# A change to a kernel

A Trainium2 kernel in Tile. Each change is traced through the code before it is run; then its result is given, and at the end why.

## The inputs

The reference program's inputs, by name, type and shape:

~~~text
x: float32 [32, 128, 128]
ctx_1024: float32 [32, 128, 128]
L0_attn_qn_w: float32 [128]
L0_attn_qn_b: float32 [128]
L0_attn_q_w: float32 [128, 128]
L0_attn_q_b: float32 [128]
L0_attn_kvn_w: float32 [128]
L0_attn_kvn_b: float32 [128]
L0_attn_kv_w: float32 [128, 256]
L0_attn_kv_b: float32 [256]
L0_attn_out_w: float32 [128, 128]
L0_attn_out_b: float32 [128]
L0_attn_ln_w: float32 [8]
L0_attn_ln_b: float32 [8]
L0_attn_rh_w: float32 [128, 1]
L0_attn_rh_b: float32 [1]
L0_xattn_w_kv: float32 [128, 2048]
L0_xattn_w_q: float32 [128, 1024]
L0_xattn_w_out1: float32 [1024, 128]
L0_xattn_w_out2: float32 [128, 128]
L0_xattn_gamma: float32 [128]
L0_ffn_router_weight: float32 [16, 128]
L0_ffn_e_bias: float32 [16]
L0_ffn_gate_w: float32 [16, 64, 128]
L0_ffn_up_w: float32 [16, 64, 128]
L0_ffn_down_w: float32 [16, 128, 64]
L0_ffn_sh_gate_w: float32 [128, 128]
L0_ffn_sh_up_w: float32 [128, 128]
L0_ffn_sh_down_w: float32 [128, 128]
L1_attn_w_qkv: float32 [384, 128]
L1_attn_w_out: float32 [128, 128]
L1_attn_sorf_signs: float32 [16, 4, 3, 64]
L1_attn_sorf_scales: float32 [16, 4, 64]
L1_xattn_w_q: float32 [128, 128]
L1_xattn_b_q: float32 [128]
L1_xattn_w_k: float32 [128, 128]
L1_xattn_b_k: float32 [128]
L1_xattn_w_v: float32 [128, 128]
L1_xattn_b_v: float32 [128]
L1_xattn_w_o: float32 [128, 128]
L1_xattn_b_o: float32 [128]
L1_ffn_gate_w: float32 [16, 128]
L1_ffn_expert_bias: float32 [16]
L1_ffn_w1: float32 [16, 128, 128]
L1_ffn_w2: float32 [16, 128, 128]
L1_ffn_w3: float32 [16, 128, 128]
L1_ffn_sw1: float32 [128, 128]
L1_ffn_sw2: float32 [128, 128]
L1_ffn_sw3: float32 [128, 128]
~~~

## The kernel

This version passes the check below. Parts that the changes do not touch are left out, as marked.

~~~python
from contextlib import ExitStack
import numpy as np
import concourse.bass as bass
import concourse.tile as tile
from concourse import mybir
from concourse._compat import with_exitstack
F32 = mybir.dt.float32
I32 = mybir.dt.int32
AF = mybir.ActivationFunctionType
ALU = mybir.AluOpType
AX = mybir.AxisListType
B, S, D = 32, 128, 128
T = B * S
GB = 4
GT = GB * S
NG = T // GT
NH, HD = 16, 8
XC, XD = 8, 64
E = 16
BIG = 1e30
def _constants():
    p = np.arange(128)
# ... lines 23 to 28 left out
    head = (p[:, None] // HD) == np.arange(NH)[None, :]
# ... lines 30 to 42 left out
    scale = np.power(f4(10.0), np.linspace(0.0, mel, 4, dtype=f4) / f4(2595.0)) - f4(1.0)
# ... lines 44 to 54 left out
def _swap(w):
    return w.reshape(*w.shape[:-1], -1, 2)[..., ::-1].reshape(w.shape)
def _layout(i):
    col = lambda v: np.asarray(v).reshape(128, 1)
    rows = lambda v, n: np.broadcast_to(np.asarray(v).reshape(1, -1), (128, n))
# ... lines 60 to 67 left out
    return {
        "par": {
# ... lines 70 to 77 left out
            "ln_w": col(np.tile(i["L0_attn_ln_w"], NH)),
            "ln_b": col(np.tile(i["L0_attn_ln_b"], NH)),
# ... lines 80 to 129 left out
def _spans(pieces):
    out, at = {}, 0
    for k, v in pieces.items():
        out[k] = (at, at + v.shape[1])
        at += v.shape[1]
    return out
class _Pieces:
    def __init__(self, tile_, spans):
        self.tile, self.spans = tile_, spans
    def __getitem__(self, name):
        a, b = self.spans[name]
        return self.tile[:, a:b]
@with_exitstack
def tile_decoder(ctx: ExitStack, tc: tile.TileContext, ins, spans, out: bass.AP, n_layers: int = 6):
    nc = tc.nc
    res = ctx.enter_context(tc.tile_pool(name="res", bufs=1))
    st = ctx.enter_context(tc.tile_pool(name="st", bufs=4))
    psum = ctx.enter_context(tc.tile_pool(name="psum", bufs=1, space=bass.MemoryType.PSUM))
    def sm(shape, name):
        return psum.tile(shape, F32, name=name, tag="sm", bufs=3)
    def sc(shape, name):
        return psum.tile(shape, F32, name=name, tag="sc", bufs=5)
    mm = nc.tensor.matmul
    def load(name, eng):
        n = ins[name].shape[1]
        t = res.tile([128, n], F32, name="in_" + name)
        eng.dma_start(out=t, in_=ins[name])
        return _Pieces(t, spans[name])
    x = [res.tile([128, GT], F32, name=f"x{g}") for g in range(NG)]
    cx = [res.tile([128, GT], F32, name=f"ctx{g}") for g in range(NG)]
    def load_groups(tiles, src, eng):
        for g in range(NG):
            eng.dma_start(out=tiles[g], in_=src[:, bass.ts(g, GT)])
    K = load("const", nc.sync)
    W0A = load("w0a", nc.scalar)
    P = load("par", nc.scalar)
    load_groups(x, ins["x"], nc.sync)
    W0X = load("w0x", nc.sync)
    load_groups(cx, ins["ctx"], nc.sync)
    W0F = load("w0f", nc.sync)
    W1A = load("w1a", nc.sync)
    W1X = load("w1x", nc.sync)
    W1F = load("w1f", nc.sync)
    ident = K["ident"]
    ones = res.tile([128, 128], F32, name="ones")
    nc.vector.memset(ones, 1.0)
    mean128 = res.tile([128, 1], F32, name="mean128")
    nc.vector.memset(mean128, 1.0 / 128)
    phi_bias = res.tile([128, 1], F32, name="phi_bias")
    nc.vector.memset(phi_bias, float(-0.5 * np.log(32.0)))
    def ring(n, shape, name, fill):
        tiles = [res.tile(shape, F32, name=f"{name}{k}") for k in range(n)]
        for t in tiles:
            fill(t)
        turn = [0]
        def take():
            turn[0] += 1
            return tiles[turn[0] % n]
        return take
    def ones_last(t):
        w = t.shape[-1]
        nc.gpsimd.memset(t[:, :, w - 1 : w], 1.0)
    v9 = ring(4, [128, NH, HD + 1], "v9_", ones_last)
    v65 = ring(2, [128, 2 * XC, XD + 1], "v65_", ones_last)
    m32 = ring(3, [128, 4, 32], "m32_", lambda t: nc.gpsimd.memset(t, 0.0))
    m64 = ring(3, [128, 2, 64], "m64_", lambda t: nc.gpsimd.memset(t, 0.0))
    def rsqrt(dst, src):
        n = src.shape[1]
        t = st.tile([128, n], F32, name=f"newton{n}")
        nc.vector.tensor_scalar(t.bitcast(I32), src.bitcast(I32), 1, None, ALU.logical_shift_right)
        nc.vector.tensor_scalar(dst.bitcast(I32), t.bitcast(I32), -1.0, float(0x5F3759DF), ALU.mult, ALU.add)
        for _ in range(3):
            nc.vector.scalar_tensor_tensor(t, dst, -0.5, dst, ALU.mult, ALU.mult)
            nc.vector.tensor_tensor(t, t, src, ALU.mult)
            nc.vector.scalar_tensor_tensor(dst, t, 1.5, dst, ALU.add, ALU.mult)
    def spread(r, nb, name):
        p = sm([128, nb * S], name)
        for b in range(nb):
            mm(p[:, bass.ts(b, S)], lhsT=r[:, b : b + 1].to_broadcast([128, 128]), rhs=ident, start=True, stop=True)
        return p
    def centered(wk, src):
        pc = sm([128, GT], "pc")
        mm(pc, lhsT=K["center"], rhs=src, start=True, stop=True)
        xc = wk.tile([128, GT], F32, name="xc", bufs=2)
        nc.scalar.copy(xc, pc)
        sq = wk.tile([128, GT], F32, name="sq", bufs=2)
        nc.scalar.activation(sq, pc, AF.Square)
        return xc, sq
    def variance(sq, nb, eps, extra=0):
        pv = sm([128, nb + extra], "pv")
        for b in range(nb):
            mm(pv[:, b : b + 1], lhsT=sq[:, bass.ts(b, S)], rhs=mean128, start=True, stop=True)
        ve = st.tile([128, nb], F32, name=f"ve{nb}")
        nc.vector.tensor_scalar(ve, pv[:, 0:nb], eps, None, ALU.add)
        return pv, ve
    def layernorm(wk, src, dst):
        xc, sq = centered(wk, src)
        _, ve = variance(sq, GB, 1e-5)
        r = st.tile([128, GB], F32, name="r")
        rsqrt(r, ve)
        pr = spread(r, GB, "pr")
        nc.vector.tensor_tensor(dst, xc, pr, ALU.mult)
    def four(ap):
        return ap.rearrange("p (b s) -> p b s", b=GB)
    def rep(ap, n, at):
        ap = ap.unsqueeze(at)
        shape = list(ap.shape)
        shape[at] = n
        return ap.to_broadcast(shape)
    def unnormalised(wk, po, n, width, name):
        rec = st.tile([128, n], F32, name="rec" + name)
        nc.vector.reciprocal(rec, po[:, :, width])
        a = wk.tile([128, n, width], F32, name="a" + name, bufs=3)
        nc.vector.tensor_tensor(a, po[:, :, 0:width], rep(rec, width, 2), ALU.mult)
        return a
    def attention8(wk, q, k, qb, kb, v, b, scale, bv, aT):
        tok = bass.ts(b, S)
        m = m32()
        for c in range(4):
            rows = slice(32 * c, 32 * c + 32)
            ps = sc([128, 4, S], "smax")
            mm(ps, lhsT=q[rows, tok], rhs=kb[rows, :, tok], start=True, stop=True)
            nc.vector.tensor_reduce(m[:, c, 0:4], ps, AX.X, ALU.max, negate=True)
        pm = sm([128, S], "pm")
        nc.tensor.transpose(pm, m.rearrange("p c r -> p (c r)"), ident)
        mb = wk.tile([128, 4, S], F32, name="mb", bufs=2)
        nc.vector.tensor_tensor(mb, rep(pm, 4, 1), rep(K["r_in_32"], S, 2), ALU.mult)
        po = sm([128, NH, HD + 1], "po")
        for c in range(4):
            rows = slice(32 * c, 32 * c + 32)
            ps = sc([128, 4, S], "scores")
            mm(ps, lhsT=ones[rows, :], rhs=mb[rows], start=True, stop=False)
            mm(ps, lhsT=k[rows, tok], rhs=qb[rows, :, tok], start=False, stop=True)
            e = wk.tile([128, 4, S], F32, name="e", bufs=4)
            nc.scalar.activation(e, ps, AF.Exp, scale=scale)
            for j in range(4):
                h = 4 * c + j
                mm(po[:, h, :], lhsT=e[:, j, :], rhs=v[:, h, :], start=True, stop=True)
        a = unnormalised(wk, po, NH, HD, "8")
        pt = sm([128, S], "pt")
        nc.tensor.transpose(pt, a.rearrange("p h d -> p (h d)"), ident)
        nc.scalar.activation(aT[:, tok], pt, AF.Identity, bias=bv)
    def values8(src, w, b):
        pv = sm([128, NH, HD], "pval")
        mm(pv, lhsT=src[:, bass.ts(b, S)], rhs=w, start=True, stop=True)
        v = v9()
        nc.vector.tensor_copy(v[:, :, 0:HD], pv)
        return v
    def add_projected(g, w, aT, bias):
        po = sm([128, GT], "proj")
        mm(po, lhsT=w, rhs=aT, start=True, stop=True)
        nc.vector.scalar_tensor_tensor(x[g], po, bias, x[g], ALU.add, ALU.add)
    def staggered(n, head, body):
        ready = head(0)
        for k in range(n):
            later = head(k + 1) if k + 1 < n else None
            body(k, ready)
            ready = later
    def l0_attn():
        wk = phase("l0a")
        scale = 1.0 / float(np.sqrt(HD))
        wf = wk.tile([128, 640], F32, name="wf", bufs=1)
        nc.vector.tensor_scalar(wf[:, 0:256], W0A.tile[:, 0:256], P["qn_w"], None, ALU.mult)
        nc.vector.tensor_scalar(wf[:, 256:640], W0A.tile[:, 256:640], P["kvn_w"], None, ALU.mult)
        pb = sm([128, 5], "pbias")
        for n in range(5):
            mm(
                pb[:, n : n + 1],
                lhsT=W0A.tile[:, bass.ts(n, 128)],
                rhs=P["qn_b"] if n < 2 else P["kvn_b"],
                start=True,
                stop=True,
            )
        bf = wk.tile([128, 5], F32, name="bf", bufs=1)
        nc.vector.tensor_tensor(bf, pb, P["bias5"], ALU.add)
        lnw4 = wk.tile([128, 4], F32, name="lnw4", bufs=1)
        nc.vector.tensor_scalar(lnw4, K["h_in_4"], P["ln_w"], None, ALU.mult)
        lnb4 = wk.tile([128, 4], F32, name="lnb4", bufs=1)
        nc.vector.tensor_scalar(lnb4, K["h_in_4"], P["ln_b"], None, ALU.mult)
        def head(g):
            xc, sq = centered(wk, x[g])
# ... lines 311 to 313 left out
            r1 = st.tile([128, GB], F32, name="r1")
            rsqrt(r1, ve)
            rad = st.tile([128, GB], F32, name="rad")
            nc.vector.tensor_tensor(rad, pv[:, GB:], r1, ALU.mult)
            nc.vector.tensor_scalar(rad, rad, P["rh_b"], 0.01, ALU.add, ALU.mult)
            nc.vector.tensor_scalar(rad, rad, 0.5, 2.0, ALU.max, ALU.min)
            rad2 = st.tile([128, GB], F32, name="rad2")
            nc.vector.tensor_tensor(rad2, rad, rad, ALU.mult)
            v2 = st.tile([128, GB], F32, name="v2")
# ... lines 323 to 325 left out
            r12 = st.tile([128, GB], F32, name="r12")
# ... lines 327 to 329 left out
            h = wk.tile([128, GT], F32, name="h", bufs=2)
            nc.vector.tensor_tensor(h, xc, pr, ALU.mult)
            heads = []
            for n, name in ((0, "q"), (2, "k")):
                t = []
                for s, table in ((n, "cos0"), (n + 1, "sin0")):
                    ps = sm([128, GT], "pqk")
                    mm(ps, lhsT=wf[:, bass.ts(s, 128)], rhs=h, start=True, stop=True)
                    y = wk.tile([128, GT], F32, name="rot" + table[:3], bufs=2)
# ... lines 339 to 346 left out
                yc = wk.tile([128, GT], F32, name="yc", bufs=2)
                nc.scalar.copy(yc, pc)
                ysq = wk.tile([128, GT], F32, name="sq", bufs=2)
                nc.scalar.activation(ysq, pc, AF.Square)
                p8 = sm([128, GB, NH], "p8")
                for b in range(GB):
                    mm(p8[:, b, :], lhsT=ysq[:, bass.ts(b, S)], rhs=K["mean8"], start=True, stop=True)
                f = st.tile([128, GB, NH], F32, name="f8")
                nc.vector.tensor_tensor(f, p8, rep(rad2, NH, 2), ALU.mult)
                nc.vector.tensor_scalar(f, f, 1e-5, None, ALU.add)
                f2 = st.tile([128, GB, NH], F32, name="f82")
                rsqrt(f2.rearrange("p b h -> p (b h)"), f.rearrange("p b h -> p (b h)"))
                nc.vector.tensor_tensor(f2, f2, rep(rad, NH, 2), ALU.mult)
                fx = wk.tile([128, GB * NH, HD], F32, name="fx", bufs=2)
                nc.scalar.copy(fx, rep(f2.rearrange("p b h -> p (b h)"), HD, 2))
                ps = sm([128, GT], "ps8")
                for b in range(GB):
                    mm(
                        ps[:, bass.ts(b, S)],
                        lhsT=fx[:, bass.ts(b, NH), :].rearrange("p h d -> p (h d)"),
                        rhs=ident,
                        start=True,
                        stop=True,
                    )
                nc.vector.tensor_tensor(yc, yc, ps, ALU.mult)
                plain = wk.tile([128, GT], F32, name=name, bufs=2)
                nc.vector.tensor_scalar(plain, yc, P["ln_w"], P["ln_b"], ALU.mult, ALU.add)
                by4 = wk.tile([128, 4, GT], F32, name=name + "b", bufs=2)
                for j in range(4):
                    w, c = lnw4[:, j : j + 1], lnb4[:, j : j + 1]
                    if j:
                        nc.scalar.activation(by4[:, j, :], yc, AF.Identity, bias=c, scale=w)
                    else:
                        nc.gpsimd.tensor_scalar(by4[:, j, :], yc, w, c, ALU.mult, ALU.add)
                heads += [plain, by4]
            return h, heads
        def body(g, made):
            h, (q, qb, k, kb) = made
            aT = wk.tile([128, GT], F32, name="aT", bufs=1)
            for b in range(GB):
                v = values8(h, wf[:, 512:640], b)
                attention8(wk, q, k, qb, kb, v, b, scale, bf[:, 4:5], aT)
            add_projected(g, W0A["o"], aT, P["out_b"])
        staggered(NG, head, body)
    def l0_xattn():
        wk = phase("l0x")
        scale = float(XD**-0.5)
        HB = 2
        HT = HB * S
        o2m = st.tile([128, 1], F32, name="o2m")
        nc.vector.tensor_reduce(o2m, W0X["o2"], AX.X, ALU.add)
        nc.vector.tensor_scalar(o2m, o2m, -1.0 / 128, None, ALU.mult)
        o2c = wk.tile([128, 128], F32, name="o2c", bufs=1)
        nc.vector.tensor_scalar(o2c, W0X["o2"], o2m, None, ALU.add)
        normed = {}
        def head(u):
            g, half = divmod(u, GB // HB)
            if half == 0:
                normed[g] = wk.tile([128, GT], F32, name="h", bufs=2)
                layernorm(wk, x[g], normed[g])
            cols = bass.ts(half, HT)
            qk = []
            for name, src in (("q", normed[g]), ("k", cx[g])):
                t = wk.tile([128, XC, HT], F32, name=name + "T", bufs=2)
                for c in range(0, XC, 2):
                    ps = sm([128, 2, HT], "pqk")
                    for d in range(2):
                        mm(
                            ps[:, d, :],
                            lhsT=W0X[name][:, bass.ts(c + d, 128)],
                            rhs=src[:, cols],
                            start=True,
                            stop=True,
                        )
                    if c % 4:
                        nc.vector.tensor_copy(t[:, c : c + 2, :], ps)
                    else:
                        nc.scalar.copy(t[:, c : c + 2, :], ps)
                qk.append(t)
            return qk
        def body(u, made):
            g, half = divmod(u, GB // HB)
            cols = bass.ts(half, HT)
            qT, kT = made
            aT = wk.tile([128, XC, HT], F32, name="aT", bufs=1)
            for b in range(HB):
                tok = bass.ts(b, S)
                v = v65()
                for n in range(2):
                    ps = sm([128, XC, XD], "pval")
                    mm(
                        ps,
                        lhsT=cx[g][:, half * HT + b * S : half * HT + (b + 1) * S],
                        rhs=W0X["v"][:, bass.ts(n, 512)],
                        start=True,
                        stop=True,
                    )
                    (nc.scalar.copy if n else nc.vector.tensor_copy)(v[:, bass.ts(n, XC), 0:XD], ps)
                m = m64()
                for n in range(2):
                    ps = [sc([128, 4, S], f"smax{r}") for r in range(2)]
                    for c in range(4):
                        for r in range(2):
                            rows = slice(64 * r, 64 * r + 64)
                            mm(
                                ps[r][:, c, :],
                                lhsT=qT[rows, 4 * n + c, tok],
                                rhs=kT[rows, 4 * n + c, tok],
                                start=True,
                                stop=True,
                            )
                    for r in range(2):
                        nc.vector.tensor_reduce(m[:, r, bass.ts(n, 4)], ps[r], AX.X, ALU.max, negate=True)
                pm = sm([128, S], "pm")
                nc.tensor.transpose(pm, m.rearrange("p r c -> p (r c)"), ident)
                mb = wk.tile([128, XC, S], F32, name="mb", bufs=2)
                nc.vector.tensor_tensor(mb, rep(pm, XC, 1), rep(K["r_in_64"], S, 2), ALU.mult)
                a = wk.tile([128, XC, 2, XD], F32, name="ax", bufs=2)
                for n in range(2):
                    ps = [sc([128, 4, S], f"scores{r}") for r in range(2)]
                    for r in range(2):
                        rows = slice(64 * r, 64 * r + 64)
                        mm(ps[r], lhsT=ones[rows, :], rhs=mb[rows, bass.ts(n, 4), :], start=True, stop=False)
                    for c in range(4):
                        for r in range(2):
                            rows = slice(64 * r, 64 * r + 64)
                            mm(
                                ps[r][:, c, :],
                                lhsT=kT[rows, 4 * n + c, tok],
                                rhs=qT[rows, 4 * n + c, tok],
                                start=False,
                                stop=(c == 3),
                            )
                    for r in range(2):
                        e = wk.tile([128, 4, S], F32, name="e", bufs=4)
                        nc.scalar.activation(e, ps[r], AF.Exp, scale=scale)
                        po = sm([128, 4, XD + 1], "po")
                        for c in range(4):
                            mm(
                                po[:, c, :],
                                lhsT=e[:, c, :],
                                rhs=v[:, 2 * (4 * n + c) + r, :],
                                start=True,
                                stop=True,
                            )
                        rec = st.tile([128, 4], F32, name="rec4")
                        nc.vector.reciprocal(rec, po[:, :, XD])
                        nc.vector.tensor_tensor(
                            a[:, bass.ts(n, 4), r, :], po[:, :, 0:XD], rep(rec, XD, 2), ALU.mult
                        )
                for n in range(2):
                    pt = sm([128, 4, S], "pt")
                    for c in range(4):
                        nc.tensor.transpose(
                            pt[:, c, :], a[:, 4 * n + c, :, :].rearrange("p r d -> p (r d)"), ident
                        )
                    nc.scalar.copy(aT[:, bass.ts(n, 4), tok], pt)
            po = sm([128, HT], "po1")
            for c in range(XC):
                mm(
                    po,
                    lhsT=W0X["o1"][:, bass.ts(c, 128)],
                    rhs=aT[:, c, :],
                    start=(c == 0),
                    stop=(c == XC - 1),
                )
            o1 = wk.tile([128, HT], F32, name="o1", bufs=2)
            nc.scalar.activation(o1, po, AF.Relu)
            pc = sm([128, HT], "po2")
            mm(pc, lhsT=o2c, rhs=o1, start=True, stop=True)
            yc = wk.tile([128, HT], F32, name="yc2", bufs=2)
            nc.scalar.copy(yc, pc)
            ysq = wk.tile([128, HT], F32, name="ysq2", bufs=2)
            nc.scalar.activation(ysq, pc, AF.Square)
            _, ve = variance(ysq, HB, 1e-5)
            r = st.tile([128, HB], F32, name="r2")
            rsqrt(r, ve)
            pr = spread(r, HB, "pr2")
            nc.vector.scalar_tensor_tensor(yc, yc, P["gamma"], pr, ALU.mult, ALU.mult)
            nc.vector.tensor_tensor(x[g][:, cols], x[g][:, cols], yc, ALU.add)
        staggered(NG * GB // HB, head, body)
    NBR = 8
    def pick(v, n, k, desc):
        m = v.shape[1]
        eq = st.tile([128, m, n], F32, name=f"eq{n}", bufs=2)
        top = st.tile([128, m], F32, name=f"top{n}", bufs=2)
        for _ in range(k):
            nc.vector.tensor_reduce(top, v, AX.X, ALU.max)
            nc.vector.tensor_tensor(eq, v, rep(top, n, 2), ALU.is_equal)
            nc.vector.tensor_tensor(eq, eq, rep(desc, m, 1), ALU.mult)
            nc.vector.tensor_reduce(top, eq, AX.X, ALU.max)
            nc.vector.tensor_tensor(eq, eq, rep(top, n, 2), ALU.is_equal)
            nc.vector.scalar_tensor_tensor(v, eq, -BIG, v, ALU.mult, ALU.add)
    def picked(v):
        nc.vector.tensor_scalar(v, v, -0.1 * BIG, None, ALU.is_lt)
    def route_groups(lg, wk):
        s = wk.tile([128, NBR, E], F32, name="s", bufs=2)
        nc.scalar.activation(s, lg, AF.Sigmoid)
        v = wk.tile([128, NBR, E], F32, name="v", bufs=2)
        nc.vector.tensor_tensor(v, s, rep(P["e_bias"], NBR, 1), ALU.add)
        v4 = v.rearrange("p b (q e) -> p (b q) e", e=4)
        pairs = wk.tile([128, NBR * 4, 6], F32, name="pairs", bufs=2)
        for d, at in ((1, 0), (2, 3), (3, 5)):
            w = 4 - d
            nc.vector.tensor_tensor(pairs[:, :, at : at + w], v4[:, :, 0:w], v4[:, :, d:4], ALU.add)
        gs = wk.tile([128, NBR, 4], F32, name="gs", bufs=2)
        nc.vector.tensor_reduce(gs.rearrange("p b q -> p (b q)"), pairs, AX.X, ALU.max)
        pick(gs, 4, 2, K["desc4"])
        picked(gs)
        nc.vector.tensor_tensor(v4, v4, rep(gs.rearrange("p b q -> p (b q)"), 4, 2), ALU.mult)
        pick(v, E, 4, K["desc16"])
        picked(v)
        nc.vector.tensor_tensor(v, v, s, ALU.mult)
        den = st.tile([128, NBR], F32, name="den")
# ... lines 561 to 563 left out
        comb = wk.tile([128, NBR, E], F32, name="comb", bufs=2)
        nc.vector.scalar_tensor_tensor(comb, v, 2.5, rep(den, E, 2), ALU.mult, ALU.mult)
        return comb
    def route_softmax(lg, wk):
        s = wk.tile([128, NBR, E], F32, name="s", bufs=2)
        nc.vector.tensor_copy(s, lg)
        v = wk.tile([128, NBR, E], F32, name="v", bufs=2)
# ... lines 571 to 575 left out
        top = st.tile([128, NBR], F32, name="rtop")
# ... lines 577 to 579 left out
        den = st.tile([128, NBR], F32, name="den")
        nc.vector.tensor_reduce(den, v, AX.X, ALU.add)
        nc.vector.reciprocal(den, den)
        comb = wk.tile([128, NBR, E], F32, name="comb", bufs=2)
        nc.vector.tensor_tensor(comb, v, rep(den, E, 2), ALU.mult)
        return comb
    def mixture(tag, W, route, per, last):
        wk = phase(tag)
        nch = E // per
        sel = wk.tile([E, E, 128 // per], F32, name="sel", bufs=1)
        nc.vector.tensor_copy(sel, rep(ident[0:E, 0:E], 128 // per, 2))
        sel = sel.rearrange("p e i -> p (e i)")
        hs = [wk.tile([128, GT], F32, name=f"hx{g}", bufs=1) for g in range(NG)]
        def head(n):
            lg = sm([128, NBR, E], "logits")
            for g in range(n * NBR // GB, (n + 1) * NBR // GB):
                layernorm(wk, x[g], hs[g])
                for b in range(GB):
                    mm(
                        lg[:, g * GB + b - n * NBR, :],
                        lhsT=hs[g][:, bass.ts(b, S)],
                        rhs=W["r"],
                        start=True,
                        stop=True,
                    )
            return route(lg, wk)
        def body(n, comb):
            for g in range(n * NBR // GB, (n + 1) * NBR // GB):
                experts(g, comb[:, bass.ts(g % (NBR // GB), GB), :])
        def experts(g, comb):
            pt = sm([E, GB, S], "pct")
            for b in range(GB):
                nc.tensor.transpose(pt[:, b, :], comb[:, b, :], ident)
            cT = wk.tile([E, GT], F32, name="cT", bufs=2)
            nc.scalar.copy(cT, pt.rearrange("p b s -> p (b s)"))
            y = sm([128, GT], "y")
            for c in range(nch + 1):
                if c < nch:
                    wg, wu, wd = (W[k][:, bass.ts(c, 128)] for k in "gud")
                else:
                    wg, wu, wd = W["sg"], W["su"], W["sd"]
                pg = sc([128, GT], "pg")
                mm(pg, lhsT=wg, rhs=hs[g], start=True, stop=True)
                pu = sc([128, GT], "pu")
                mm(pu, lhsT=wu, rhs=hs[g], start=True, stop=True)
                sg = wk.tile([128, GT], F32, name="sg", bufs=3)
                nc.scalar.activation(sg, pg, AF.Silu)
                nc.vector.tensor_tensor(sg, sg, pu, ALU.mult)
                if c < nch:
                    pb = sc([128, GT], "pcomb")
                    mm(
                        pb,
                        lhsT=sel[:, bass.ts(c, 128)],
                        rhs=cT,
                        start=True,
                        stop=True,
                    )
                    nc.vector.tensor_tensor(sg, sg, pb, ALU.mult)
                mm(y, lhsT=wd, rhs=sg, start=(c == 0), stop=(c == nch))
            nc.vector.tensor_tensor(x[g], x[g], y, ALU.add)
            if last:
                nc.sync.dma_start(out=out[:, bass.ts(g, GT)], in_=x[g])
        staggered(NG * GB // NBR, head, body)
    def l1_attn():
        wk = phase("l1a")
        NF = 32
        had = K["hadamard"][0:64, :]
        w1 = wk.tile([64, NH, HD], F32, name="fw1", bufs=1)
        nc.vector.tensor_tensor(w1, rep(P["s2"][0:64, :], HD, 2), rep(had[:, 0:HD], NH, 1), ALU.mult)
        p1 = sm([64, NH, HD], "fp1")
        mm(p1, lhsT=had, rhs=w1, start=True, stop=True)
        w2 = wk.tile([64, NH, HD], F32, name="fw2", bufs=1)
        nc.vector.tensor_tensor(w2, p1, rep(P["s3"][0:64, :], HD, 2), ALU.mult)
        p2 = sm([NF, NH, HD], "fp2")
        mm(p2, lhsT=had[:, 0:NF], rhs=w2, start=True, stop=True)
        w3 = wk.tile([NF, NH, HD], F32, name="fw3", bufs=1)
# ... lines 656 to 658 left out
        mh = wk.tile([128, NF], F32, name="mh", bufs=1)
        nc.vector.tensor_scalar(mh, p3, P["s1"], 1.0 / 4096, ALU.mult, ALU.mult)
        feat = wk.tile([128, NH, NF], F32, name="feat", bufs=1)
        nc.vector.tensor_tensor(feat, rep(mh, NH, 1), rep(K["head"], NF, 2), ALU.mult)
        nrm = wk.tile([128, NH, NF], F32, name="nrm", bufs=1)
        nc.vector.tensor_scalar(nrm, rep(K["head"], NF, 2), -0.5, None, ALU.mult)
        feat, nrm = (t.rearrange("p h f -> p (h f)") for t in (feat, nrm))
        def head(g):
            h = wk.tile([128, GT], F32, name="h", bufs=2)
            layernorm(wk, x[g], h)
            rot = []
            for name in "qk":
                t = []
                for w, table in ((name, "cos1"), (name + "s", "sin1")):
                    ps = sm([128, GT], "pqk")
                    mm(ps, lhsT=W1A[w], rhs=h, start=True, stop=True)
                    y = wk.tile([128, GT], F32, name="rot" + table[:3], bufs=2)
                    nc.vector.tensor_tensor(four(y), four(ps), rep(K[table], GB, 1), ALU.mult)
                    t.append(y)
                y = wk.tile([128, GT], F32, name="rot" + name, bufs=2)
                nc.gpsimd.tensor_tensor(y, t[0], t[1], ALU.add)
                y2 = wk.tile([128, GT], F32, name="rot2" + name, bufs=2)
                nc.scalar.activation(y2, y, AF.Square)
                rot += [y, y2]
            return h, rot
        def body(g, made):
            h, (q, q2, k, k2) = made
            qphi = wk.tile([128, 4, GT], F32, name="qphi", bufs=2)
            for c in range(4):
                ps = sc([128, GT], "pphi")
                mm(ps, lhsT=feat[:, bass.ts(c, 128)], rhs=q, start=True, stop=False)
                mm(ps, lhsT=nrm[:, bass.ts(c, 128)], rhs=q2, start=False, stop=True)
                nc.scalar.activation(qphi[:, c, :], ps, AF.Exp, bias=phi_bias)
            aT = wk.tile([128, GT], F32, name="aT", bufs=1)
            for b in range(GB):
                tok = bass.ts(b, S)
                v = values8(h, W1A["v"], b)
                ps = sc([128, 4, 128], "pkphi")
                mm(ps, lhsT=k[:, tok], rhs=feat, start=True, stop=False)
                mm(ps, lhsT=k2[:, tok], rhs=nrm, start=False, stop=True)
                kphi = wk.tile([128, 4, 128], F32, name="kphi", bufs=3)
                nc.scalar.activation(kphi, ps, AF.Exp, bias=phi_bias)
                pS = sm([128, 4, 4, HD + 1], "pS")
                for c in range(4):
                    mm(pS[:, c, :, :], lhsT=kphi[:, c, :], rhs=v[:, bass.ts(c, 4), :], start=True, stop=True)
                sb = wk.tile([128, 4, 4, HD + 1], F32, name="sb", bufs=3)
                nc.vector.tensor_tensor(sb, pS, rep(rep(K["q_of_32"], 4, 1), HD + 1, 3), ALU.mult)
                po = sm([128, NH, HD + 1], "po")
                for c in range(4):
                    mm(po[:, bass.ts(c, 4), :], lhsT=qphi[:, c, tok], rhs=sb[:, c, :, :], start=True, stop=True)
                den = st.tile([128, NH], F32, name="den16")
                nc.vector.tensor_scalar(den, po[:, :, HD], 1e-6, None, ALU.max)
                nc.vector.reciprocal(den, den)
                a = wk.tile([128, NH, HD], F32, name="a", bufs=3)
                nc.vector.tensor_tensor(a, po[:, :, 0:HD], rep(den, HD, 2), ALU.mult)
                pt = sm([128, S], "pt")
                nc.tensor.transpose(pt, a.rearrange("p h d -> p (h d)"), ident)
                nc.scalar.copy(aT[:, tok], pt)
            po = sm([128, GT], "proj")
            mm(po, lhsT=W1A["o"], rhs=aT, start=True, stop=True)
            nc.vector.tensor_tensor(x[g], x[g], po, ALU.add)
        staggered(NG, head, body)
    def l1_xattn():
        wk = phase("l1x")
        scale = 1.0 / float(np.sqrt(HD))
        def head(g):
            h = wk.tile([128, GT], F32, name="h", bufs=2)
            layernorm(wk, x[g], h)
            heads = []
            for name, src in (("q", h), ("k", cx[g])):
                ps = sm([128, GT], "pqk")
                mm(ps, lhsT=W1X[name], rhs=src, start=True, stop=True)
                plain = wk.tile([128, GT], F32, name=name, bufs=2)
                nc.scalar.activation(plain, ps, AF.Identity, bias=P["b_" + name])
                by4 = wk.tile([128, 4, GT], F32, name=name + "b", bufs=2)
                for j in range(4):
                    eng = nc.vector if j % 2 else nc.gpsimd
                    eng.tensor_scalar(by4[:, j, :], plain, K["h_in_4"][:, j : j + 1], None, ALU.mult)
                heads += [plain, by4]
            return heads
        def body(g, made):
            q, qb, k, kb = made
            aT = wk.tile([128, GT], F32, name="aT", bufs=1)
            for b in range(GB):
                v = values8(cx[g], W1X["v"], b)
                attention8(wk, q, k, qb, kb, v, b, scale, P["b_v"], aT)
            add_projected(g, W1X["o"], aT, P["b_o"])
        staggered(NG, head, body)
    phases = []
    def phase(name):
        return phases[-1].enter_context(tc.tile_pool(name=name, bufs=2, reuse_waits="tile"))
    layers = (
        l0_attn,
        l0_xattn,
        lambda: mixture("l0f", W0F, route_groups, 2, n_layers == 3),
        l1_attn,
        l1_xattn,
        lambda: mixture("l1f", W1F, route_softmax, 1, True),
    )
    for layer in layers[:n_layers]:
        with ExitStack() as stack:
            phases.append(stack)
            layer()
    if n_layers not in (3, 6):
        for g in range(NG):
            nc.sync.dma_start(out=out[:, bass.ts(g, GT)], in_=x[g])
def kernel(n_layers=6, **inputs):
    import concourse.bacc as _bacc
# ... lines 767 to 773 left out
    arrays["ctx"] = np.ascontiguousarray(np.asarray(inputs["ctx_1024"]).reshape(T, D).T)
    nc = _bacc.Bacc("TRN2", target_bir_lowering=False, num_devices=1)
    ins = {
        n: nc.dram_tensor(f"in_{n}_dram", a.shape, mybir.dt.from_np(a.dtype), kind="ExternalInput").ap()
        for n, a in arrays.items()
    }
    out = nc.dram_tensor("out_0_dram", (D, T), F32, kind="ExternalOutput").ap()
    with tile.TileContext(nc) as tc:
        tile_decoder(tc, ins, spans, out, n_layers)
    r = _run(nc, [{f"in_{n}_dram": a for n, a in arrays.items()}], core_ids=[0])
    return np.ascontiguousarray(r.results[0]["out_0_dram"].T).reshape(B, S, D)
~~~

## The check

Each version is built for the chip and then run in the instruction-level simulator with its race detector on. The run must end, and the outputs must be finite and agree with the reference within bounds. A version can fail by a data race, a semaphore race, a deadlock, NaN or inf, wrong values, a read of memory that it has not written, or a refusal by the build. The simulator fills memory that was never written with NaN and refuses most reads of bytes that still belong to an earlier tile. Tile gives a tile its slot at its first write; tiles of one tag take their slots in the order in which the code first writes them, while other ready work may be reordered; a deadlock over slots is found when the kernel is built.

## Change 1, to the kernel above

~~~diff
--- before.py
+++ after.py
@@ -150,9 +150,9 @@
     def sc(shape, name):
         return psum.tile(shape, F32, name=name, tag="sc", bufs=5)
     mm = nc.tensor.matmul
-    def load(name, eng):
+    def load(name, eng, tag=None):
         n = ins[name].shape[1]
-        t = res.tile([128, n], F32, name="in_" + name)
+        t = res.tile([128, n], F32, name="in_" + name, tag=tag or name)
         eng.dma_start(out=t, in_=ins[name])
         return _Pieces(t, spans[name])
     x = [res.tile([128, GT], F32, name=f"x{g}") for g in range(NG)]
@@ -164,12 +164,11 @@
     W0A = load("w0a", nc.scalar)
     P = load("par", nc.scalar)
     load_groups(x, ins["x"], nc.sync)
-    W0X = load("w0x", nc.sync)
+    W0X = load("w0x", nc.sync, "wide")
     load_groups(cx, ins["ctx"], nc.sync)
     W0F = load("w0f", nc.sync)
     W1A = load("w1a", nc.sync)
     W1X = load("w1x", nc.sync)
-    W1F = load("w1f", nc.sync)
     ident = K["ident"]
     ones = res.tile([128, 128], F32, name="ones")
     nc.vector.memset(ones, 1.0)
@@ -190,7 +189,7 @@
         w = t.shape[-1]
         nc.gpsimd.memset(t[:, :, w - 1 : w], 1.0)
     v9 = ring(4, [128, NH, HD + 1], "v9_", ones_last)
-    v65 = ring(2, [128, 2 * XC, XD + 1], "v65_", ones_last)
+    v65 = ring(3, [128, 2 * XC, XD + 1], "v65_", ones_last)
     m32 = ring(3, [128, 4, 32], "m32_", lambda t: nc.gpsimd.memset(t, 0.0))
     m64 = ring(3, [128, 2, 64], "m64_", lambda t: nc.gpsimd.memset(t, 0.0))
     def rsqrt(dst, src):
@@ -236,39 +235,6 @@
         shape = list(ap.shape)
         shape[at] = n
         return ap.to_broadcast(shape)
-    def unnormalised(wk, po, n, width, name):
-        rec = st.tile([128, n], F32, name="rec" + name)
-        nc.vector.reciprocal(rec, po[:, :, width])
-        a = wk.tile([128, n, width], F32, name="a" + name, bufs=3)
-        nc.vector.tensor_tensor(a, po[:, :, 0:width], rep(rec, width, 2), ALU.mult)
-        return a
-    def attention8(wk, q, k, qb, kb, v, b, scale, bv, aT):
-        tok = bass.ts(b, S)
-        m = m32()
-        for c in range(4):
-            rows = slice(32 * c, 32 * c + 32)
-            ps = sc([128, 4, S], "smax")
-            mm(ps, lhsT=q[rows, tok], rhs=kb[rows, :, tok], start=True, stop=True)
-            nc.vector.tensor_reduce(m[:, c, 0:4], ps, AX.X, ALU.max, negate=True)
-        pm = sm([128, S], "pm")
-        nc.tensor.transpose(pm, m.rearrange("p c r -> p (c r)"), ident)
-        mb = wk.tile([128, 4, S], F32, name="mb", bufs=2)
-        nc.vector.tensor_tensor(mb, rep(pm, 4, 1), rep(K["r_in_32"], S, 2), ALU.mult)
-        po = sm([128, NH, HD + 1], "po")
-        for c in range(4):
-            rows = slice(32 * c, 32 * c + 32)
-            ps = sc([128, 4, S], "scores")
-            mm(ps, lhsT=ones[rows, :], rhs=mb[rows], start=True, stop=False)
-            mm(ps, lhsT=k[rows, tok], rhs=qb[rows, :, tok], start=False, stop=True)
-            e = wk.tile([128, 4, S], F32, name="e", bufs=4)
-            nc.scalar.activation(e, ps, AF.Exp, scale=scale)
-            for j in range(4):
-                h = 4 * c + j
-                mm(po[:, h, :], lhsT=e[:, j, :], rhs=v[:, h, :], start=True, stop=True)
-        a = unnormalised(wk, po, NH, HD, "8")
-        pt = sm([128, S], "pt")
-        nc.tensor.transpose(pt, a.rearrange("p h d -> p (h d)"), ident)
-        nc.scalar.activation(aT[:, tok], pt, AF.Identity, bias=bv)
     def values8(src, w, b):
         pv = sm([128, NH, HD], "pval")
         mm(pv, lhsT=src[:, bass.ts(b, S)], rhs=w, start=True, stop=True)
@@ -285,6 +251,69 @@
             later = head(k + 1) if k + 1 < n else None
             body(k, ready)
             ready = later
+    def pipeline(n, *stages):
+        state = {}
+        for t in range(n + len(stages) - 1):
+            for k, stage in enumerate(stages):
+                if 0 <= t - k < n:
+                    state[t - k] = stage(t - k, state.get(t - k))
+    def grouped(head, per=GB):
+        made = {}
+        def get(u):
+            for h in (u // per, (u + 1) // per):
+                if h not in made and h < NG * GB // per:
+                    made[h] = head(h)
+            return made[u // per]
+        return get
+    def attention8(wk, head, w_v, bv, scale, finish):
+        made, aTs = grouped(head), {}
+        quarters = [slice(32 * c, 32 * c + 32) for c in range(4)]
+        def shifts(u, _):
+            g, b = divmod(u, GB)
+            tok = bass.ts(b, S)
+            _, q, _, _, kb = made(u)
+            m = m32()
+            for c, rows in enumerate(quarters):
+                ps = sc([128, 4, S], "smax")
+                mm(ps, lhsT=q[rows, tok], rhs=kb[rows, :, tok], start=True, stop=True)
+                nc.vector.tensor_reduce(m[:, c, 0:4], ps, AX.X, ALU.max, negate=True)
+            pm = sm([128, S], "pm")
+            nc.tensor.transpose(pm, m.rearrange("p c r -> p (c r)"), ident)
+            mb = wk.tile([128, 4, S], F32, name="mb", bufs=2)
+            nc.vector.tensor_tensor(mb, rep(pm, 4, 1), rep(K["r_in_32"], S, 2), ALU.mult)
+            return mb
+        def weights(u, mb):
+            g, b = divmod(u, GB)
+            tok = bass.ts(b, S)
+            src, _, qb, k, _ = made(u)
+            ps = [sc([128, 4, S], "scores") for _ in quarters]
+            for p, rows in zip(ps, quarters):
+                mm(p, lhsT=ones[rows, :], rhs=mb[rows], start=True, stop=False)
+            for p, rows in zip(ps, quarters):
+                mm(p, lhsT=k[rows, tok], rhs=qb[rows, :, tok], start=False, stop=True)
+            es = []
+            for p in ps:
+                es.append(wk.tile([128, 4, S], F32, name="e", bufs=8))
+                nc.scalar.activation(es[-1], p, AF.Exp, scale=scale)
+            return es, values8(src, w_v, b)
+        def average(u, made_):
+            g, b = divmod(u, GB)
+            es, v = made_
+            po = sm([128, NH, HD + 1], "po")
+            for h in range(NH):
+                mm(po[:, h, :], lhsT=es[h // 4][:, h % 4, :], rhs=v[:, h, :], start=True, stop=True)
+            rec = st.tile([128, NH], F32, name="rec16")
+            nc.vector.reciprocal(rec, po[:, :, HD])
+            a = wk.tile([128, NH, HD], F32, name="a", bufs=3)
+            nc.vector.tensor_tensor(a, po[:, :, 0:HD], rep(rec, HD, 2), ALU.mult)
+            pt = sm([128, S], "pt")
+            nc.tensor.transpose(pt, a.rearrange("p h d -> p (h d)"), ident)
+            if b == 0:
+                aTs[g] = wk.tile([128, GT], F32, name="aT", bufs=2)
+            nc.scalar.activation(aTs[g][:, bass.ts(b, S)], pt, AF.Identity, bias=bv)
+            if b == GB - 1:
+                finish(g, aTs.pop(g))
+        pipeline(NG * GB, shifts, weights, average)
     def l0_attn():
         wk = phase("l0a")
         scale = 1.0 / float(np.sqrt(HD))
@@ -379,15 +408,15 @@
                     else:
                         nc.gpsimd.tensor_scalar(by4[:, j, :], yc, w, c, ALU.mult, ALU.add)
                 heads += [plain, by4]
-            return h, heads
-        def body(g, made):
-            h, (q, qb, k, kb) = made
-            aT = wk.tile([128, GT], F32, name="aT", bufs=1)
-            for b in range(GB):
-                v = values8(h, wf[:, 512:640], b)
-                attention8(wk, q, k, qb, kb, v, b, scale, bf[:, 4:5], aT)
-            add_projected(g, W0A["o"], aT, P["out_b"])
-        staggered(NG, head, body)
+            return h, *heads
+        attention8(
+            wk,
+            head,
+            wf[:, 512:640],
+            bf[:, 4:5],
+            scale,
+            lambda g, aT: add_projected(g, W0A["o"], aT, P["out_b"]),
+        )
     def l0_xattn():
         wk = phase("l0x")
         scale = float(XD**-0.5)
@@ -424,83 +453,86 @@
                         nc.scalar.copy(t[:, c : c + 2, :], ps)
                 qk.append(t)
             return qk
-        def body(u, made):
-            g, half = divmod(u, GB // HB)
+        made, aTs = grouped(head, HB), {}
+        halves = [slice(64 * r, 64 * r + 64) for r in range(2)]
+        def shifts(u, _):
+            tok = bass.ts(u % HB, S)
+            qT, kT = made(u)
+            m = m64()
+            for n in range(2):
+                ps = [sc([128, 4, S], f"smax{r}") for r in range(2)]
+                for c in range(4):
+                    for p, rows in zip(ps, halves):
+                        cc = 4 * n + c
+                        mm(p[:, c, :], lhsT=qT[rows, cc, tok], rhs=kT[rows, cc, tok], start=True, stop=True)
+                for r in range(2):
+                    nc.vector.tensor_reduce(m[:, r, bass.ts(n, 4)], ps[r], AX.X, ALU.max, negate=True)
+            pm = sm([128, S], "pm")
+            nc.tensor.transpose(pm, m.rearrange("p r c -> p (r c)"), ident)
+            mb = wk.tile([128, XC, S], F32, name="mb", bufs=2)
+            nc.vector.tensor_tensor(mb, rep(pm, XC, 1), rep(K["r_in_64"], S, 2), ALU.mult)
+            return mb
+        def weights(u, mb):
+            tok = bass.ts(u % HB, S)
+            qT, kT = made(u)
+            es = []
+            for n in range(2):
+                ps = [sc([128, 4, S], f"scores{r}") for r in range(2)]
+                for p, rows in zip(ps, halves):
+                    mm(p, lhsT=ones[rows, :], rhs=mb[rows, bass.ts(n, 4), :], start=True, stop=False)
+                for c in range(4):
+                    for p, rows in zip(ps, halves):
+                        cc = 4 * n + c
+                        mm(p[:, c, :], lhsT=kT[rows, cc, tok], rhs=qT[rows, cc, tok], start=False, stop=(c == 3))
+                for p in ps:
+                    es.append(wk.tile([128, 4, S], F32, name="e", bufs=8))
+                    nc.scalar.activation(es[-1], p, AF.Exp, scale=scale)
+            v = v65()
+            for n in range(2):
+                ps = sm([128, XC, XD], "pval")
+                mm(
+                    ps,
+                    lhsT=cx[u // GB][:, bass.ts(u % GB, S)],
+                    rhs=W0X["v"][:, bass.ts(n, 512)],
+                    start=True,
+                    stop=True,
+                )
+                (nc.scalar.copy if n else nc.vector.tensor_copy)(v[:, bass.ts(n, XC), 0:XD], ps)
+            return es, v
+        def average(u, made_):
+            es, v = made_
+            a = wk.tile([128, XC, 2, XD], F32, name="ax", bufs=2)
+            for n in range(2):
+                for r in range(2):
+                    po = sm([128, 4, XD + 1], "po")
+                    for c in range(4):
+                        mm(
+                            po[:, c, :],
+                            lhsT=es[2 * n + r][:, c, :],
+                            rhs=v[:, 2 * (4 * n + c) + r, :],
+                            start=True,
+                            stop=True,
+                        )
+                    rec = st.tile([128, 4], F32, name="rec4")
+                    nc.vector.reciprocal(rec, po[:, :, XD])
+                    nc.vector.tensor_tensor(
+                        a[:, bass.ts(n, 4), r, :], po[:, :, 0:XD], rep(rec, XD, 2), ALU.mult
+                    )
+            if u % HB == 0:
+                aTs[u // HB] = wk.tile([128, XC, HT], F32, name="aT", bufs=1)
+            aT = aTs[u // HB]
+            for n in range(2):
+                pt = sm([128, 4, S], "pt")
+                for c in range(4):
+                    nc.tensor.transpose(
+                        pt[:, c, :], a[:, 4 * n + c, :, :].rearrange("p r d -> p (r d)"), ident
+                    )
+                nc.scalar.copy(aT[:, bass.ts(n, 4), bass.ts(u % HB, S)], pt)
+            if u % HB == HB - 1:
+                finish(u // HB, aTs.pop(u // HB))
+        def finish(w, aT):
+            g, half = divmod(w, GB // HB)
             cols = bass.ts(half, HT)
-            qT, kT = made
-            aT = wk.tile([128, XC, HT], F32, name="aT", bufs=1)
-            for b in range(HB):
-                tok = bass.ts(b, S)
-                v = v65()
-                for n in range(2):
-                    ps = sm([128, XC, XD], "pval")
-                    mm(
-                        ps,
-                        lhsT=cx[g][:, half * HT + b * S : half * HT + (b + 1) * S],
-                        rhs=W0X["v"][:, bass.ts(n, 512)],
-                        start=True,
-                        stop=True,
-                    )
-                    (nc.scalar.copy if n else nc.vector.tensor_copy)(v[:, bass.ts(n, XC), 0:XD], ps)
-                m = m64()
-                for n in range(2):
-                    ps = [sc([128, 4, S], f"smax{r}") for r in range(2)]
-                    for c in range(4):
-                        for r in range(2):
-                            rows = slice(64 * r, 64 * r + 64)
-                            mm(
-                                ps[r][:, c, :],
-                                lhsT=qT[rows, 4 * n + c, tok],
-                                rhs=kT[rows, 4 * n + c, tok],
-                                start=True,
-                                stop=True,
-                            )
-                    for r in range(2):
-                        nc.vector.tensor_reduce(m[:, r, bass.ts(n, 4)], ps[r], AX.X, ALU.max, negate=True)
-                pm = sm([128, S], "pm")
-                nc.tensor.transpose(pm, m.rearrange("p r c -> p (r c)"), ident)
-                mb = wk.tile([128, XC, S], F32, name="mb", bufs=2)
-                nc.vector.tensor_tensor(mb, rep(pm, XC, 1), rep(K["r_in_64"], S, 2), ALU.mult)
-                a = wk.tile([128, XC, 2, XD], F32, name="ax", bufs=2)
-                for n in range(2):
-                    ps = [sc([128, 4, S], f"scores{r}") for r in range(2)]
-                    for r in range(2):
-                        rows = slice(64 * r, 64 * r + 64)
-                        mm(ps[r], lhsT=ones[rows, :], rhs=mb[rows, bass.ts(n, 4), :], start=True, stop=False)
-                    for c in range(4):
-                        for r in range(2):
-                            rows = slice(64 * r, 64 * r + 64)
-                            mm(
-                                ps[r][:, c, :],
-                                lhsT=kT[rows, 4 * n + c, tok],
-                                rhs=qT[rows, 4 * n + c, tok],
-                                start=False,
-                                stop=(c == 3),
-                            )
-                    for r in range(2):
-                        e = wk.tile([128, 4, S], F32, name="e", bufs=4)
-                        nc.scalar.activation(e, ps[r], AF.Exp, scale=scale)
-                        po = sm([128, 4, XD + 1], "po")
-                        for c in range(4):
-                            mm(
-                                po[:, c, :],
-                                lhsT=e[:, c, :],
-                                rhs=v[:, 2 * (4 * n + c) + r, :],
-                                start=True,
-                                stop=True,
-                            )
-                        rec = st.tile([128, 4], F32, name="rec4")
-                        nc.vector.reciprocal(rec, po[:, :, XD])
-                        nc.vector.tensor_tensor(
-                            a[:, bass.ts(n, 4), r, :], po[:, :, 0:XD], rep(rec, XD, 2), ALU.mult
-                        )
-                for n in range(2):
-                    pt = sm([128, 4, S], "pt")
-                    for c in range(4):
-                        nc.tensor.transpose(
-                            pt[:, c, :], a[:, 4 * n + c, :, :].rearrange("p r d -> p (r d)"), ident
-                        )
-                    nc.scalar.copy(aT[:, bass.ts(n, 4), tok], pt)
             po = sm([128, HT], "po1")
             for c in range(XC):
                 mm(
@@ -524,7 +556,7 @@
             pr = spread(r, HB, "pr2")
             nc.vector.scalar_tensor_tensor(yc, yc, P["gamma"], pr, ALU.mult, ALU.mult)
             nc.vector.tensor_tensor(x[g][:, cols], x[g][:, cols], yc, ALU.add)
-        staggered(NG * GB // HB, head, body)
+        pipeline(NG * GB, shifts, weights, average)
     NBR = 8
     def pick(v, n, k, desc):
         m = v.shape[1]
@@ -735,16 +767,11 @@
                     eng = nc.vector if j % 2 else nc.gpsimd
                     eng.tensor_scalar(by4[:, j, :], plain, K["h_in_4"][:, j : j + 1], None, ALU.mult)
                 heads += [plain, by4]
-            return heads
-        def body(g, made):
-            q, qb, k, kb = made
-            aT = wk.tile([128, GT], F32, name="aT", bufs=1)
-            for b in range(GB):
-                v = values8(cx[g], W1X["v"], b)
-                attention8(wk, q, k, qb, kb, v, b, scale, P["b_v"], aT)
-            add_projected(g, W1X["o"], aT, P["b_o"])
-        staggered(NG, head, body)
-    phases = []
+            return cx[g], *heads
+        attention8(
+            wk, head, W1X["v"], P["b_v"], scale, lambda g, aT: add_projected(g, W1X["o"], aT, P["b_o"])
+        )
+    phases, late = [], {}
     def phase(name):
         return phases[-1].enter_context(tc.tile_pool(name=name, bufs=2, reuse_waits="tile"))
     layers = (
@@ -753,12 +780,14 @@
         lambda: mixture("l0f", W0F, route_groups, 2, n_layers == 3),
         l1_attn,
         l1_xattn,
-        lambda: mixture("l1f", W1F, route_softmax, 1, True),
+        lambda: mixture("l1f", late["w1f"], route_softmax, 1, True),
     )
     for layer in layers[:n_layers]:
         with ExitStack() as stack:
             phases.append(stack)
             layer()
+        if layer is l0_xattn:
+            late["w1f"] = load("w1f", nc.sync, "wide")
     if n_layers not in (3, 6):
         for g in range(NG):
             nc.sync.dma_start(out=out[:, bass.ts(g, GT)], in_=x[g])
~~~

### Trace

**Step 1. Hunks in order.**
- `load` gains a tag. W0X takes tag `"wide"` in pool `res` (bufs=1), and the early W1F load goes.
- `v65` ring grows from 2 to 3 tiles of 16*65*4 = 4160 bytes.
- `unnormalised` and the old `attention8` are removed.
- `pipeline`, `grouped` and a new three-stage `attention8` are added. They touch tags `sm` and `sc`, `mb` (2), `e` (8), `a` (3), `aT` (2) and `rec16`.
- `l0_attn` returns `h, *heads` and calls `attention8`.
- `l0_xattn` is split into shifts, weights, average and finish, with `e` at 8, `ax` at 2 and `aT` at 1.
- `l1_xattn` returns `cx[g], *heads`.
- `late["w1f"]` is loaded after `l0_xattn` under tag `"wide"`.

**Step 2. Is W0X still needed when W1F lands?** The readers of W0X are `o2m`, `o2c`, `head` (q, k), `weights` (v) and `finish` (o1). All are traced inside `l0_xattn`. The test `layer is l0_xattn` holds for the same function object in `layers`, and the load follows it. The two tiles share one slot, so the W1F DMA waits for W0X's release, which depends on all its accessors. On the sync queue W0F, W1A and W1X are issued earlier, and only output DMAs come later. No reader of W0X waits on anything behind this DMA. The lambda reads `late["w1f"]` only when layer six runs, after the assignment. Closed.

**Step 3. Does it fit?** W0X holds q, k, v and o1 of 1024 columns each and o2 of 128: 4224 columns, 16896 bytes. W1F has 16 chunks in each of g, u and d, at least 6144 columns, so it sets the slot size and 16896 bytes are saved. Against the passing kernel:
- `l0_attn`: +4160 (v65), +4*2048 = 8192 (e), +2048 (aT), -16896, net -2496.
- `l1_xattn`: the same, -2496.
- `l0_xattn`: +4160 + 8192 - 16896 = -4544.
- Other phases: 4160 - 16896 = -12736.

Tag `a` replaces `a8` with the same 3*512 bytes, and `rec16` replaces `rec8` at 64 bytes. Every phase needs less than before. PSUM stays at 3+5 = 8 banks.

**Step 4. Tuple order.** `heads` is [q, qb, k, kb], so the result is (src, q, qb, k, kb). `_, q, _, _, kb = made(u)` takes q and kb. `src, _, qb, k, _` takes src, qb and k. These match the old operands of the maximum and of the scores. `src` is h in layer 0 and `cx[g]` in layer 1, as `values8` had. In `pipeline`, `state[u]` is mb after stage 0, (es, v) after stage 1, and each next stage unpacks that.

**Step 5. Pipeline trips in attention8.** At t=0 shifts(0) runs and head(0) is made. t=1 runs shifts(1), weights(0). t=2 runs shifts(2), weights(1), average(0). t=33 runs only average(31).
- mb: mb(2) is first written at t=2, after weights(0) read mb(0) at t=1. Two slots suffice.
- e: at t=2 weights(1) fills tiles 4 to 7 while es(0) still awaits average(0). That is 8 live. At t=3 weights(2) writes tile 8, and average(0) is already traced. Exactly 8 suffice.
- v9: two live of four.
- m32: read by the transpose in its own stage. Columns 4 and up of each block keep the memset zeros, since only `m[:, c, 0:4]` is written.

**Step 6. Does an early head deadlock over q, qb, k, kb, h with two slots?** `grouped` makes head(1) at u=3 and head(2) at u=7. The third tiles need group 0 released. Its last reader is weights(3) at t=4, before t=7. At u=31 the candidate h=8 is refused by `h < NG * GB // per`. weights(u) never makes a new head, since shifts(u) already did. Closed.

**Step 7. PSUM holding.** weights takes four `scores` tiles of five, and their Exp readers need only `e`. The next stage's `smax` tiles then have slots returned by earlier readers. In `sm`, `pm` is released by mb, `po` by `rec` and `a`, `pt` by the activation, and `pval` by its copy. None needs a fourth later `sm` tile before its reader runs. Tags are granted in code order, and here each holder's last reader is written before the tile that needs its slot, so the earliest unfinished holder can proceed.

**Step 8. Accumulation and row tiles.** The four ones-matmuls use `start=True`, then four score matmuls use `start=False`. Would a start clear another group's bits? The Trainium skill's PSUM page puts the cleared region at one bank by the written quadrants, and each `p` is its own 2 KiB bank of 512 fp32. Only one start lands in each. The same page warns against different row tiles writing one bank together. Rows 32c go only to `ps[c]`, and in `l0_xattn` rows of half r go only to `ps[r]`. Slot reuse waits for the Exp or reduction between them. Closed.

**Step 9. l0_xattn trips.** HB=2, so head(1) is made at u=1, head(2) at u=3 and head(16) never. The third qT/kT is needed at t=3, and group 0's last reader is weights(1) at t=2. `normed[2]`, the third `h`, is made in head(4), after head(1) last read `normed[0]`. The layernorm of x[g] occurs at half 0, in head(2g), before finish(2g) changes x[g]. head(2g+1) uses the stored `normed[g]`.

**Step 10. Indices.** For u=7: `cx[1][:, ts(3, S)]`. The old form has w=3, g=1, half=1, b=1, giving 256+128 = 384, which is the same. `es[2*n+r]` matches the append order n, then r. v65 has three tiles and two live. The head index 2*(4n+c)+r is unchanged.

**Step 11. aT with one slot in l0_xattn.** aT(1) is first written in average(2), after finish(0) ran in average(1) and its po1 matmuls read aT(0). Both 128-column halves are written by u%2=0 and 1 before finish reads all of `aT[:, c, :]`. In attention8 four quarters are written before `finish` at b=3. `aTs.pop` drops only the Python entry.

**Step 12. Names and engines.** `finish` is defined before `pipeline` is called. `unnormalised` has no user left. No instruction moves to another engine, and GpSimd still touches only SBUF. Lines 311 to 313, 323 to 325, 327 to 329 and 339 to 346 of `l0_attn` are left out, but the diff does not change them.

**Step 13. Weighing.** No fault was found. The riskiest access is the W1F DMA into W0X's slot, closed by its placement after `layer()` for `l0_xattn` and the release of W0X after all accessors. Next is `e` with exactly eight tiles, closed by `average` preceding the following `weights`. The arithmetic per batch is unchanged, so a pass is forecast.

Verdict before the run: it passes the check (chance of passing: 91 in 100).

### Result

The version passed the check.

## Why change 1 passed

A near version deadlocked:

~~~text
DeadlockException: Deadlock detected!
Tile in_w1f_8554 (needed by I-8555, InstDMACopy from kernel.py::156) is waiting for a slot of tag 'wide' of pool 'res' (bufs=1); all of that tag's slots are held by in_w0x_94.
Tile h_731 (needed by I-732, InstTensorTensor from kernel.py::360) is waiting for a slot of tag 'h' (without tag= or offset=, a tile's tag is its name) of pool 'l0a' (bufs=2); all of that tag's slots are held by h_219, h_384.
If the tiles on a line above must be live at the same time, raise bufs= for their tag or give some of them another tag.
  line 810, in kernel: with tile.TileContext(nc) as tc:
~~~

From that version to this one:

~~~diff
--- before.py
+++ after.py
@@ -261,5 +261,5 @@
         made = {}
         def get(u):
-            for h in (u // per, u // per + 1):
+            for h in (u // per, (u + 1) // per):
                 if h not in made and h < NG * GB // per:
                     made[h] = head(h)
~~~

The place where it could most easily have broken is when `grouped` makes the next head. `h`, `q`, `qb`, `k` and `kb` have two slots each. With `(u // per, (u + 1) // per)`, head(1) is made at u=3 and head(2) at u=7. Group 0's last readers, the matmuls and `values8` of weights(3), are written at t=4, so they come before head(2)'s tiles.

The near version's `u // per + 1` makes head(2) inside shifts(4). In `pipeline`, that comes before weights(3) of the same t. The message shows `h_731` waiting for tag `h` in pool `l0a`, with `h_219` and `h_384` holding both slots. Likely these are groups 2, 0 and 1. `h_219` cannot be released, because `values8` of weights(3) still reads it. That `values8` also takes an `sm` tile, `pval`, whose turn comes after those of head(2), so reordering likely cannot rescue it.

The line `in_w1f_8554` held by `in_w0x_94` is likely only downstream: W0X's readers in `l0_xattn` sit behind the stalled layer. In the passing version the same shared slot builds.

The rule, from the stated Tile behaviour and the message: a tile of a full tag needs an older tile whose last reader precedes it in code order or can be reordered ahead of it.

The trace in hindsight. The forecast was right. Step 6 decided it: head(2) at u=7 against weights(3) at t=4, and head 8 refused by `h < NG * GB // per`; all recount correctly. Step 9 does the same for `l0_xattn`, with head(2) at u=3 and weights(1) at t=2. Step 13 ranked the W1F slot and the eight `e` tiles as riskiest and left out the head timing, where the near version broke. Step 3's widths (4224 columns, at least 6144) are inferred from slices, since `_layout` is partly left out. The pass settles that space and slot order build, and that the W0X slot can be reused; it settles nothing about the chip.

To carry over. When a loop becomes a staged pipeline with a look-ahead producer, find the trip at which the producer asks for its third tile of a two-slot tag, and check that the delayed stage's last read of the first tile is written earlier in the code.
